# Rescheduling the attention and FFN pipeline: earlier query prefetch on the sync queue, regrouped scalar-engine copies and exponentials, and the output-projection matmul moved among the score units

A Trainium2 kernel in raw Bass, reviewed for correctness before it was run.

## The reference

~~~python
import numpy as np
import jax
import jax.numpy as jnp
def _softmax(x, axis=-1):
    return jax.nn.softmax(x, axis=axis)
def _gelu(x):
    return jax.nn.gelu(x, approximate=True)
def _silu(x):
    return jax.nn.silu(x)
def _sigmoid(x):
    return jax.nn.sigmoid(x)
def _layernorm(x, axis=-1, eps=1e-05):
    m = jnp.mean(x, axis=axis, keepdims=True)
    v = jnp.var(x, axis=axis, keepdims=True)
    return (x - m) / jnp.sqrt(v + eps)
def _scatter_add(tgt, idx, src, axis=0):
    return tgt.at[idx].add(src)
def _segment_sum(src, seg, n):
    return jax.ops.segment_sum(src, seg, n)
kernel_name = 'mk_seq_preln_d1_jaxref_r4_6c3fa7'
def setup_inputs(seed: int=0):
    np.random.seed(seed)
    _w = jnp.asarray
    def _L0_attn_setup():
        import jax, jax.numpy as jnp
        import numpy as np
        WIDTH = 256
        NUM_HEADS = 16
        HEAD_DIM = WIDTH // NUM_HEADS
        WINDOW = 64
        BATCH = 2
        SEQ = 512
        _MIN_LOGITS_VALUE = -1e+30
        key = jax.random.key(seed)
        ks = jax.random.split(key, 6)
        std = 1.0 / np.sqrt(WIDTH)
        x = jax.random.normal(ks[0], (BATCH, SEQ, WIDTH), dtype=jnp.float32)
        Wq = jax.random.normal(ks[1], (WIDTH, WIDTH), dtype=jnp.float32) * std
        Wk = jax.random.normal(ks[2], (HEAD_DIM, WIDTH), dtype=jnp.float32) * std
        Wv = jax.random.normal(ks[3], (HEAD_DIM, WIDTH), dtype=jnp.float32) * std
        Wf = jax.random.normal(ks[4], (WIDTH, WIDTH), dtype=jnp.float32) * std
        bf = jnp.zeros((WIDTH,), dtype=jnp.float32)
        return {'x': x, 'Wq': Wq, 'Wk': Wk, 'Wv': Wv, 'Wf': Wf, 'bf': bf}
    _L0_attn_in = _L0_attn_setup()
    def _L0_ffn_setup():
        import jax, jax.numpy as jnp
        import numpy as np
        ALPHA = 1.0
        key = jax.random.key(seed)
        ks = jax.random.split(key, 7)
        B, S, IN, OUT = (8, 2048, 256, 256)
        RANK, DDIM, UDIM = (4, 100, 50)
        return {'hidden_states': jax.random.normal(ks[0], (B, S, IN), dtype=jnp.float32), 'W': jax.random.normal(ks[1], (OUT, IN), dtype=jnp.float32) * 0.02, 'b': jax.random.normal(ks[2], (OUT,), dtype=jnp.float32) * 0.02, 'lora_down': jax.random.normal(ks[3], (RANK, DDIM), dtype=jnp.float32) * 0.1, 'lora_up': jax.random.normal(ks[4], (UDIM, RANK), dtype=jnp.float32) * 0.1, 'down_aux': jax.random.normal(ks[5], (DDIM, IN), dtype=jnp.float32) * 0.03, 'up_aux': jax.random.normal(ks[6], (OUT, UDIM), dtype=jnp.float32) * 0.03}
    _L0_ffn_in = _L0_ffn_setup()
    _d = {'L0_attn_x': _L0_attn_in['x'], 'L0_attn_Wq': _L0_attn_in['Wq'], 'L0_attn_Wk': _L0_attn_in['Wk'], 'L0_attn_Wv': _L0_attn_in['Wv'], 'L0_attn_Wf': _L0_attn_in['Wf'], 'L0_attn_bf': _L0_attn_in['bf'], 'L0_ffn_W': _L0_ffn_in['W'], 'L0_ffn_b': _L0_ffn_in['b'], 'L0_ffn_lora_down': _L0_ffn_in['lora_down'], 'L0_ffn_lora_up': _L0_ffn_in['lora_up'], 'L0_ffn_down_aux': _L0_ffn_in['down_aux'], 'L0_ffn_up_aux': _L0_ffn_in['up_aux']}
    _x0 = _d['L0_attn_x']
    _d['L0_attn_x'] = jax.random.normal(jax.random.fold_in(jax.random.key(seed), 1), (4, 2048, 256), dtype=_x0.dtype)
    del _x0
    return _d
def reference(L0_attn_x, L0_attn_Wq, L0_attn_Wk, L0_attn_Wv, L0_attn_Wf, L0_attn_bf, L0_ffn_W, L0_ffn_b, L0_ffn_lora_down, L0_ffn_lora_up, L0_ffn_down_aux, L0_ffn_up_aux):
    def _L0_attn_ref(x, Wq, Wk, Wv, Wf, bf):
        import jax, jax.numpy as jnp
        import numpy as np
        WIDTH = 256
        NUM_HEADS = 16
        HEAD_DIM = WIDTH // NUM_HEADS
        WINDOW = 64
        BATCH = 2
        SEQ = 512
        _MIN_LOGITS_VALUE = -1e+30
        b, t, _ = x.shape
        q = (x @ Wq.T).reshape(b, t, NUM_HEADS, HEAD_DIM)
        k = x @ Wk.T
        v = x @ Wv.T
        scale = 1.0 / np.sqrt(HEAD_DIM)
        logits = jnp.einsum('btnh,bsh->bnts', q, k) * scale
        pos = jnp.arange(t)
        mask = jnp.abs(pos[:, None] - pos[None, :]) <= WINDOW
        masked = jnp.where(mask[None, None, :, :], logits, _MIN_LOGITS_VALUE)
        probs = jax.nn.softmax(masked.astype(jnp.float32), axis=-1).astype(logits.dtype)
        out = jnp.einsum('bnts,bsh->btnh', probs, v).reshape(b, t, WIDTH)
        return out @ Wf.T + bf
    def _L0_ffn_ref(hidden_states, W, b, lora_down, lora_up, down_aux, up_aux):
        import jax, jax.numpy as jnp
        import numpy as np
        ALPHA = 1.0
        lilora_weight = up_aux @ (lora_up @ (lora_down @ down_aux))
        base = jnp.einsum('bsi,oi->bso', hidden_states, W) + b
        delta = jnp.einsum('bsi,oi->bso', hidden_states, lilora_weight)
        return base + ALPHA * delta
    x = L0_attn_x
    x = x + _L0_attn_ref(_layernorm(x, axis=-1), L0_attn_Wq, L0_attn_Wk, L0_attn_Wv, L0_attn_Wf, L0_attn_bf)
    x = x + _L0_ffn_ref(_layernorm(x, axis=-1), L0_ffn_W, L0_ffn_b, L0_ffn_lora_down, L0_ffn_lora_up, L0_ffn_down_aux, L0_ffn_up_aux)
    return x
_drawn_inputs = setup_inputs
def setup_inputs(seed=0):
    import zlib
    import numpy as np
    out = dict(_drawn_inputs(seed))
    spreads = {'L0_attn_bf': (0.0, 0.1)}
    factors = {'L0_ffn_b': 2.966,
     'L0_ffn_lora_down': 3.012,
     'L0_ffn_lora_up': 3.366,
     'L0_ffn_down_aux': 3.17,
     'L0_ffn_up_aux': 3.12}
    for name, (base, spread) in spreads.items():
        noise = np.random.default_rng([zlib.crc32(name.encode()), seed]).standard_normal(out[name].shape)
        drawn = base * np.exp(spread * noise) if base else spread * noise
        out[name] = jnp.asarray(drawn.astype(out[name].dtype))
    for name, factor in factors.items():
        out[name] = (out[name] * factor).astype(out[name].dtype)
    return out
~~~

## The kernel before

This version passed the check below.

~~~python
from contextlib import ExitStack
import concourse.bass as bass
from concourse import mybir
F32 = mybir.dt.float32
BF16 = mybir.dt.bfloat16
ALU = mybir.AluOpType
ACT = mybir.ActivationFunctionType
AX = mybir.AxisListType
P = 128
BATCH, SEQ, WIDTH = 4, 2048, 256
HEADS, HD = 16, 16
WINDOW = 64
TOKENS = BATCH * SEQ
TILE = 512
TILES = TOKENS // TILE
TJ = TILE // P
BLOCKS = TOKENS // P
BPS = SEQ // P
GQ = 32
GROUPS = P // GQ
GWIN = GQ + 2 * WINDOW
KWIN = P + 2 * WINDOW
LP = SEQ + 2 * WINDOW
VW = 32
KV = 2 * HD
PARTS = 3
KROWS = 6 * HD
KEDGE = KROWS + 1
KALL = KEDGE + PARTS
KSTORE = PARTS * HD + KALL - KROWS
FC = WIDTH // P
RING = 4
UNITS = 2 * GROUPS
STU = GROUPS + 1
NEG = -1.0e30
EPS = 1e-5
SCALE = HD ** -0.5
DDIM, UDIM, RANK = 100, 50, 4
S_DMAS = PARTS + TJ
K_DMAS = 3
Q_DMAS = 6
def wait(engine, semaphore, value):
    if isinstance(value, int) and value <= 0:
        return
    engine.wait_ge(semaphore, value)
def there(i, n):
    return not isinstance(i, int) or 0 <= i < n
def seen(count):
    return min(count, BLOCKS) if isinstance(count, int) else count
def build(nc, x, wq_t, wkv_t, wf_t, bf_rows, wffn_t, b_rows, down_t, up_t, down_aux, up_aux_t,
          edge_rows, onehot, corners, rem_mask, onehot_cols, ident, ident_b,
          ones_row, out):
    q_scr = nc.dram_tensor("q_scratch", (PARTS, WIDTH, TOKENS), BF16, kind="Internal").ap()
    k_scr = nc.dram_tensor("k_scratch", (KSTORE, BATCH * LP), BF16, kind="Internal").ap()
    v_scr = nc.dram_tensor("v_scratch", (BATCH * LP, VW), F32, kind="Internal").ap()
    ctx = ExitStack()
    with ctx:
        def sb(name, shape, dt=F32):
            return ctx.enter_context(nc.sbuf_tensor(name, shape, dt))
        def sem(name):
            return ctx.enter_context(nc.semaphore(name))
        wq = sb("wq", [P, FC, WIDTH])
        wkv = sb("wkv", [P, FC, KV])
        wf = sb("wf", [P, FC, WIDTH])
        bf_bc = sb("bf_bc", [P, WIDTH])
        b_bc = sb("b_bc", [P, WIDTH])
        wffn = sb("wffn", [P, FC, WIDTH])
        weff = sb("weff", [P, FC, WIDTH])
        downT = sb("downT", [DDIM, RANK])
        upT = sb("upT", [RANK, UDIM])
        daux = sb("daux", [DDIM, WIDTH])
        uauxT = sb("uauxT", [UDIM, WIDTH])
        low1 = sb("low1", [RANK, WIDTH])
        low2 = sb("low2", [UDIM, WIDTH])
        hot = sb("hot", [GQ, P], BF16)
        corner = sb("corner", [GQ, 2, 2, GQ], BF16)
        remm = sb("remm", [GQ, P], BF16)
        hotc = sb("hotc", [GQ, HEADS * GQ], BF16)
        idf = sb("idf", [P, P])
        idb = sb("idb", [P, P], BF16)
        tick = sb("tick", [1, 1])
        ptick = sb("ptick", [1, GROUPS])
        neghalf = sb("neghalf", [P, TJ])
        bdmask = sb("bdmask", [P, GROUPS, VW])
        zero = sb("zero", [P, P])
        xt = sb("xt", [P, 2, TJ, WIDTH])
        st1 = sb("st1", [P, TJ, 6])
        mv1 = sb("mv1", [P, TJ, 2])
        ve1 = sb("ve1", [P, TJ])
        rs1 = sb("rs1", [P, TJ])
        xn = sb("xn", [P, 2, TJ, WIDTH])
        xnT = sb("xnT", [P, 2, FC, TILE])
        qp = sb("qp", [P, 2, PARTS, FC, TILE], BF16)
        qr = sb("qr", [P, FC, TILE])
        kvS = sb("kvS", [P, P])
        kp = sb("kp", [P, 2, PARTS, P], BF16)
        kr = sb("kr", [P, P])
        vn = sb("vn", [P, 2, TJ, VW])
        qin = sb("qin", [KROWS, 2, HEADS, 2 * P], BF16)
        qs = sb("qs", [KALL, RING, GROUPS, HEADS, GQ], BF16)
        ks = sb("ks", [KALL, RING, KWIN], BF16)
        vm = sb("vm", [P, RING, GROUPS + 1, VW])
        vbd = sb("vbd", [P, 2, GROUPS, VW])
        xr = sb("xr", [P, RING, WIDTH])
        mx = sb("mx", [P, 2, 16])
        mp = sb("mp", [P, P // 16, 16], BF16)
        mr = sb("mr", [P, 2, 16])
        mt = sb("mt", [PARTS * 16, 2, P], BF16)
        pm = sb("pm", [P, 2, GROUPS, HEADS * GQ])
        pr = sb("pr", [P, 2, HEADS * GQ])
        ot = sb("ot", [P, HEADS, VW])
        rden = sb("rden", [P, HEADS])
        on = sb("on", [P, WIDTH])
        onT = sb("onT", [P, FC, P])
        x2 = sb("x2", [P, WIDTH])
        st2 = sb("st2", [P, 6])
        mv2 = sb("mv2", [P, 2])
        ve2 = sb("ve2", [P, 1])
        rs2 = sb("rs2", [P, 1])
        x2n = sb("x2n", [P, WIDTH])
        x2nT = sb("x2nT", [P, FC, P])
        x2b = sb("x2b", [P, WIDTH])
        ob = sb("ob", [P, 4, WIDTH])
        bank = [ctx.enter_context(nc.psum_tensor(f"bank{i}", [P, 512], F32)) for i in range(5)]
        qbank = ctx.enter_context(nc.psum_tensor("qbank", [P, FC, 512], F32))
        b7 = ctx.enter_context(nc.psum_tensor("bank7", [P, 512], F32))
        sbank, tbank, pvbank, xtbank, trbank, dbank = bank[0:2], bank[2:4], bank[4], qbank[:, 0], qbank[:, 1], b7
        s_early = sem("s_early")
        s_const = sem("s_const")
        s_set = sem("s_set")
        s_zero = sem("s_zero")
        s_halo = sem("s_halo")
        s_low = sem("s_low")
        s_lowc = sem("s_lowc")
        s_weff = sem("s_weff")
        s_x1 = [sem(f"s_x1_{i}") for i in range(2)]
        s_st1, s_mv1, s_ve1, s_rs1, s_xn = (sem(n) for n in ("s_st1", "s_mv1", "s_ve1", "s_rs1", "s_xn"))
        s_tr1, s_xnT, s_q, s_kv, s_vt = (sem(n) for n in ("s_tr1", "s_xnT", "s_q", "s_kv", "s_vt"))
        s_q1, s_qr, s_q2, s_q3 = (sem(n) for n in ("s_q1", "s_qr", "s_q2", "s_q3"))
        s_kvs, s_k1, s_kr, s_k2, s_k3, s_vn = (sem(n) for n in ("s_kvs", "s_k1", "s_kr", "s_k2", "s_k3", "s_vn"))
        s_stq = [sem(f"s_stq{i}") for i in range(2)]
        s_stv = [sem(f"s_stv{i}") for i in range(2)]
        s_qin = [sem(f"s_qin{i}") for i in range(2)]
        s_qs = sem("s_qs")
        s_k = [sem(f"s_k_{i}") for i in range(RING)]
        s_v = [sem(f"s_v{i}") for i in range(RING)]
        s_xin = [sem(f"s_xin{i}") for i in range(RING // 2)]
        s_m = [sem(f"s_m{i}") for i in range(RING)]
        s_out = [sem(f"s_out{i}") for i in range(2)]
        s_sc, s_mx, s_mp1, s_mr1, s_mp2, s_mr2, s_mp = (sem(n) for n in (
            "s_sc", "s_mx", "s_mp1", "s_mr1", "s_mp2", "s_mr2", "s_mp"))
        s_mtp, s_mt = sem("s_mtp"), sem("s_mt")
        s_stp, s_ex, s_sel, s_vbd = (sem(n) for n in ("s_stp", "s_ex", "s_sel", "s_vbd"))
        s_pv, s_ot, s_rd, s_on = (sem(n) for n in ("s_pv", "s_ot", "s_rd", "s_on"))
        s_ntp, s_onT, s_wf, s_xb, s_x2, s_st2, s_mv2, s_ve2, s_rs2 = (sem(n) for n in (
            "s_ntp", "s_onT", "s_wf", "s_xb", "s_x2", "s_st2", "s_mv2", "s_ve2", "s_rs2"))
        s_x2n, s_xtp, s_x2nT, s_ffn, s_x2b, s_ob = (sem(n) for n in (
            "s_x2n", "s_xtp", "s_x2nT", "s_ffn", "s_x2b", "s_ob"))
        consts = [
            (idf[:], ident), (wkv[:], wkv_t.rearrange("(c p) n -> p c n", p=P)),
            (wq[:], wq_t.rearrange("(c p) n -> p c n", p=P)),
            (wf[:], wf_t.rearrange("(c p) n -> p c n", p=P)), (wffn[:], wffn_t.rearrange("(c p) n -> p c n", p=P)),
            (bf_bc[:], bf_rows), (b_bc[:], b_rows), (downT[:], down_t), (upT[:], up_t), (daux[:], down_aux),
            (uauxT[:], up_aux_t), (hot[:], onehot), (corner[:], corners), (remm[:], rem_mask),
            (hotc[:], onehot_cols), (idb[:], ident_b),
            (qs[KROWS:KEDGE].rearrange("o r g h q -> o (r g h q)"), ones_row),
        ]
        EARLY = 3
        block = ctx.enter_context(nc.Block())
        def p1_loop(engine, step):
            for s in range(-2, 4):
                step(s, s % 2)
            with engine.Fori(2, TILES // 2 - 2) as i:
                for u in range(2):
                    step(2 * i + u, u)
            for s in range(TILES - 4, TILES - 1):
                step(s, s % 2)
        def between(p1, setup, p2):
            p2(-1, 3)
            setup(0)
            p1(TILES - 1, 1)
            p2(0, 0)
            setup(1)
            p1(TILES, 0)
            p2(1, 1)
            setup(2)
        def p2_loop(engine, step):
            for n in range(2, 8):
                step(n, n % 4)
            with engine.Fori(2, BLOCKS // 4 - 1) as t:
                for u in range(4):
                    step(4 * t + u, u)
            for n in range(BLOCKS - 4, BLOCKS + 5):
                step(n, n % 4)
        @block.sync
        def _(sp):
            def load_x(ld, par):
                sp.dma_start(xt[:, par], x[bass.ds(ld * TILE, TILE), :].rearrange("(j p) f -> p j f", p=P)
                             ).then_inc(s_x1[par], 16)
            load_x(0, 0)
            for dst, src in consts[:EARLY]:
                sp.dma_start(dst, src).then_inc(s_early, 16)
            load_x(1, 1)
            for dst, src in consts[EARLY:]:
                sp.dma_start(dst, src).then_inc(s_const, 16)
            def halos():
                sp.wait_ge(s_zero, 1)
                sp.dma_start(k_scr[PARTS * HD:KSTORE, :], edge_rows).then_inc(s_halo, 16)
                for at in (0, WINDOW + SEQ):
                    sp.dma_start(k_scr[0:PARTS * HD, :].rearrange("r (b l) -> r b l", b=BATCH)[:, :, at:at + WINDOW],
                                 zero[0:PARTS * HD, :].bitcast(BF16)).then_inc(s_halo, 16)
                    sp.dma_start(v_scr.rearrange("(b l) c -> l b c", b=BATCH)[at:at + WINDOW],
                                 zero[0:WINDOW, :]).then_inc(s_halo, 16)
            def p1(s, par):
                ld, pj, vt = s + 4, s, s - 1
                if there(ld, TILES):
                    wait(sp, s_xn, ld - 1)
                    load_x(ld, par)
                if there(pj, TILES):
                    wait(sp, s_q3, FC * (pj + 1))
                    for a in range(PARTS):
                        sp.dma_start(q_scr[a, :, bass.ds(pj * TILE, TILE)].rearrange("(c p) t -> p c t", p=P),
                                     qp[:, par, a]).then_inc(s_stq[par], 16)
                    wait(sp, s_k3, pj + 1)
                    at = pj * TILE + (pj // 4) * (LP - SEQ) + WINDOW
                    for j in range(TJ):
                        sp.dma_start(k_scr[0:PARTS * HD, bass.ds(at + j * P, P)].rearrange("(a d) t -> d a t", d=HD),
                                     kp[j * KV:j * KV + HD, par]).then_inc(s_stq[par], 16)
                if there(vt, TILES):
                    wait(sp, s_vn, vt + 1)
                    at = vt * TILE + (vt // 4) * (LP - SEQ) + WINDOW
                    sp.dma_start(v_scr[bass.ds(at, TILE), :].rearrange("(j p) c -> p j c", p=P),
                                 vn[:, 1 - par]).then_inc(s_stv[1 - par], 16)
            def loads(n, u):
                a, vb, xb_ = n, n - 1, n - 2
                if u % 2 == 0 and there(a, BLOCKS):
                    wait(sp, s_qs, GROUPS * (a - 2))
                    row = 0
                    for part, copies in ((0, 3), (1, 2), (2, 1)):
                        for _ in range(copies):
                            sp.dma_start(qin[row:row + HD, u // 2],
                                         q_scr[part, :, bass.ds(a * P, 2 * P)].rearrange("(h d) t -> d h t", d=HD)
                                         ).then_inc(s_qin[u // 2], 16)
                            row += HD
                if there(a, BLOCKS):
                    wait(sp, s_stp, STU * (a - 3))
                    sl = u
                    at = a * P + (a // BPS) * (LP - SEQ)
                    for row, k_row, rows in ((0, 0, 3 * HD), (3 * HD, HD, 2 * HD), (5 * HD, 2 * HD, KSTORE - 2 * HD)):
                        sp.dma_start(ks[row:row + rows, sl], k_scr[k_row:k_row + rows, bass.ds(at, KWIN)]
                                     ).then_inc(s_k[sl], 16)
                if there(vb, BLOCKS):
                    sl = (u - 1) % 4
                    wait(sp, s_pv, vb - 3)
                    at = vb * P + (vb // BPS) * (LP - SEQ)
                    row = v_scr[bass.ds(at, P), :]
                    sp.dma_start(vm[:, sl], bass.AP(row.tensor, row.offset, [[VW, P], [GQ * VW, GROUPS + 1], [1, VW]])
                                 ).then_inc(s_v[sl], 16)
                if u % 2 == 0 and there(xb_, BLOCKS):
                    sl = (u - 2) % 4
                    wait(sp, s_x2, xb_ - 2)
                    sp.dma_start(xr[:, sl:sl + 2], x[bass.ds(xb_ * P, 2 * P), :].rearrange(
                        "(i p) f -> p i f", p=P)).then_inc(s_xin[sl // 2], 16)
            def stores(n, u):
                m, e = n - 2, n - 5
                if there(m, BLOCKS):
                    sl = (u - 2) % 4
                    wait(sp, s_mt, m + 1)
                    sp.dma_start(qs[KEDGE:KALL, sl].rearrange("o g h q -> o (g h q)"), mt[:, u % 2]
                                 ).then_inc(s_m[sl], 16)
                if u % 2 == 0 and there(e, BLOCKS):
                    sl = (u - 6) % 4
                    wait(sp, s_ob, e + 1)
                    sp.dma_start(out[bass.ds((e - 1) * P, 2 * P), :].rearrange("(i p) f -> p i f", p=P),
                                 ob[:, sl:sl + 2]).then_inc(s_out[sl // 2], 16)
            for s in range(-2, 4):
                p1(s, s % 2)
                if s == -2:
                    halos()
            with sp.Fori(2, TILES // 2 - 2) as i:
                for u in range(2):
                    p1(2 * i + u, u)
            p1(TILES - 4, 0)
            sp.wait_ge(s_halo, 16 * 5)
            for par in range(2):
                sp.wait_ge(s_stq[par], 16 * S_DMAS)
                sp.wait_ge(s_stv[par], 16)
            for n in range(3):
                loads(n, n)
                p1(TILES - 3 + n, (n + 1) % 2)
            p1(TILES, 0)
            stores(2, 2)
            for n in range(3, 8):
                if n == 7:
                    for par in range(2):
                        sp.wait_ge(s_stq[par], S_DMAS * 16 * TILES // 2)
                        sp.wait_ge(s_stv[par], 16 * TILES // 2)
                loads(n, n % 4)
                stores(n, n % 4)
            with sp.Fori(2, BLOCKS // 4) as t:
                for u in range(4):
                    loads(4 * t + u, u)
                    stores(4 * t + u, u)
            for n in range(BLOCKS, BLOCKS + 5):
                loads(n, n % 4)
                stores(n, n % 4)
            for par in range(2):
                sp.wait_ge(s_out[par], 16 * BLOCKS // 4)
        @block.tensor
        def _(pe):
            pe.wait_ge(s_early, 16 * EARLY)
            def p1(s, par):
                tr, pj, vt = s + 1, s, s - 1
                def q(h):
                    if there(pj, TILES):
                        wait(pe, s_qr, FC * (pj - 1) + h + 1)
                        for c in range(FC):
                            mm = pe.matmul(qbank[:, h], wq[:, c, h * P:(h + 1) * P], xnT[:, par, c],
                                           start=(c == 0), stop=(c == FC - 1))
                        mm.then_inc(s_q, 1)
                if there(vt, TILES):
                    wait(pe, s_kvs, vt + 1)
                    wait(pe, s_vn, vt)
                    pe.transpose(bank[3][:, 0:P], kvS[:], idf[:]).then_inc(s_vt, 1)
                if there(pj, TILES):
                    wait(pe, s_xnT, (pj + 1) * FC)
                    wait(pe, s_kvs, pj)
                    for c in range(FC):
                        for j in range(TJ):
                            mm = pe.matmul(bank[2][j * KV:(j + 1) * KV, 0:P], wkv[:, c],
                                           xnT[:, par, c, j * P:(j + 1) * P], start=(c == 0), stop=(c == FC - 1),
                                           skip_group_check=True)
                    mm.then_inc(s_kv, 1)
                q(0)
                if there(tr, TILES):
                    wait(pe, s_xn, tr + 1)
                    wait(pe, s_xnT, tr * FC)
                    for c in range(FC):
                        for j in range(TJ):
                            mm = pe.transpose(bank[c][:, j * P:(j + 1) * P],
                                              xn[:, 1 - par, j, c * P:(c + 1) * P], idf[:])
                        mm.then_inc(s_tr1, 1)
                q(1)
            p1_loop(pe, p1)
            def setup(k):
                if k == 0:
                    pe.wait_ge(s_const, 16 * (len(consts) - EARLY))
                    pe.matmul(bank[4][0:RANK, 0:WIDTH], downT[:], daux[:], start=True, stop=True
                              ).then_inc(s_low, 1)
                    pe.wait_ge(s_xnT, FC * TILES)
                elif k == 1:
                    pe.wait_ge(s_lowc, 1)
                    pe.matmul(bank[4][0:UDIM, 0:WIDTH], upT[:], low1[:], start=True, stop=True).then_inc(s_low, 1)
                    pe.wait_ge(s_qr, FC * TILES)
                else:
                    pe.wait_ge(s_lowc, 2)
                    for c in range(FC):
                        mm = pe.matmul(bank[4][:, c * WIDTH:(c + 1) * WIDTH], low2[:, c * P:(c + 1) * P], uauxT[:],
                                       start=True, stop=True)
                    mm.then_inc(s_low, 1)
                    pe.wait_ge(s_vn, TILES)
                    pe.wait_ge(s_weff, 1)
            def scores(n, u, j):
                g, hp = j // 2, j % 2
                tile = sbank[j % 2]
                wait(pe, s_mx, UNITS * n + j - 1)
                for k in range(2):
                    h = 8 * hp + 4 * k
                    pe.matmul(tile[:, k * GWIN:(k + 1) * GWIN], qs[0:KEDGE, u, g, h:h + 4],
                              ks[0:KEDGE, u, g * GQ:g * GQ + GWIN], start=(k == 0), stop=False,
                              skip_group_check=True)
                dst = tile[:, 0:2 * GWIN].rearrange("p (k s c) -> p k s c", k=2, c=GQ)[:, :, 0:5:4, :]
                pe.matmul(dst, hot[:], corner[:], start=False, stop=True, skip_group_check=True).then_inc(s_sc, 1)
            def scores_t(n, u, j):
                tile = tbank[(STU * u + j) % 2]
                if j == 0:
                    wait(pe, s_m[u], 16 * (n // 4 + 1))
                wait(pe, s_ex, STU * n + j - 1)
                if j < GROUPS:
                    pe.matmul(tile[:, :], ks[0:KALL, u, j * GQ:j * GQ + P], qs[0:KALL, u, j],
                              start=True, stop=True).then_inc(s_stp, 1)
                else:
                    for g in range(GROUPS):
                        at = P + g * GQ
                        pe.matmul(tile[g * GQ:(g + 1) * GQ, :], ks[0:KALL, u, at:at + GQ],
                                  qs[0:KALL, u, g], start=True, stop=False,
                                  skip_group_check=True)
                    pe.matmul(tile[:, :], remm[:], hotc[:], start=False, stop=True,
                              skip_group_check=True).then_inc(s_stp, 1)
            def times_v(n, u, last):
                par = u % 2
                if last:
                    wait(pe, s_ex, STU * (n + 1))
                    wait(pe, s_vbd, n + 1)
                    pe.matmul(pvbank[:, :], vbd[:, par].rearrange("p g c -> p (g c)"), pr[:, par],
                              start=False, stop=True, skip_group_check=True).then_inc(s_pv, 1)
                else:
                    wait(pe, s_ot, n)
                    wait(pe, s_v[u], 16 * (n // 4 + 1))
                    wait(pe, s_sel, GROUPS * (n + 1))
                    for g in range(GROUPS):
                        pe.matmul(pvbank[g * VW:(g + 1) * VW, :], vm[:, u, g], pm[:, par, g],
                                  start=True, stop=False, skip_group_check=True)
            def p2(n, u):
                m, c, b, e = n - 1, n - 2, n - 3, n - 4
                um, uc, ub, ue = ((u - k) % 4 for k in (1, 2, 3, 4))
                def s(*units):
                    if there(n, BLOCKS):
                        for j in units:
                            scores(n, u, j)
                def st(j):
                    if there(c, BLOCKS):
                        scores_t(c, uc, j)
                if there(n, BLOCKS):
                    wait(pe, s_qs, GROUPS * (n + 1))
                    wait(pe, s_k[u], 16 * K_DMAS * (n // 4 + 1))
                s(0)
                if there(b, BLOCKS):
                    times_v(b, ub, 0)
                    times_v(b, ub, 1)
                s(1)
                if there(m, BLOCKS):
                    wait(pe, s_mp, m + 1)
                    wait(pe, s_onT, m - 2)
                    pe.transpose(trbank[:, 0:P // 2].bitcast(BF16), mp[:].rearrange("p a c -> p (a c)"),
                                 idb[:]).then_inc(s_mtp, 1)
                if there(e, BLOCKS):
                    wait(pe, s_x2n, e + 1)
                    wait(pe, s_x2nT, e)
                    for k in range(FC):
                        mm = pe.transpose(xtbank[:, k * P:(k + 1) * P], x2n[:, k * P:(k + 1) * P], idf[:])
                    mm.then_inc(s_xtp, 1)
                st(0)
                s(2)
                st(1)
                s(3)
                if there(e, BLOCKS):
                    wait(pe, s_x2nT, e + 1)
                    wait(pe, s_x2, e + 1)
                    for k in range(FC):
                        mm = pe.matmul(dbank[:, 0:WIDTH], x2nT[:, k], weff[:, k], start=(k == 0),
                                       stop=(k == FC - 1))
                    mm.then_inc(s_ffn, 1)
                s(4)
                st(2)
                if there(b, BLOCKS):
                    wait(pe, s_on, b + 1)
                    wait(pe, s_mt, seen(b + 3))
                    for k in range(FC):
                        mm = pe.transpose(trbank[:, k * P:(k + 1) * P], on[:, k * P:(k + 1) * P], idf[:])
                    mm.then_inc(s_ntp, 1)
                st(3)
                s(5, 6)
                if there(b, BLOCKS):
                    wait(pe, s_onT, b + 1)
                    wait(pe, s_ob, b)
                    for k in range(FC):
                        mm = pe.matmul(dbank[:, 0:WIDTH], onT[:, k], wf[:, k], start=(k == 0),
                                       stop=(k == FC - 1))
                    mm.then_inc(s_wf, 1)
                st(4)
                s(7)
            between(p1, setup, p2)
            p2_loop(pe, p2)
        @block.scalar
        def _(act):
            def p1(s, par):
                tr, pj = s + 1, s
                def q1(h):
                    if there(pj, TILES):
                        wait(act, s_q, FC * pj + h + 1)
                        act.copy(qp[:, par, 0, h], qbank[:, h]).then_inc(s_q1, 1)
                if there(pj, TILES):
                    wait(act, s_kv, pj + 1)
                    wait(act, s_vt, pj)
                    wait(act, s_kr, pj)
                    act.copy(kvS[:], bank[2][:, 0:P]).then_inc(s_kvs, 1)
                    wait(act, s_stq[par], S_DMAS * 16 * (pj // 2))
                q1(0)
                if there(pj, TILES):
                    wait(act, s_kvs, pj + 1)
                    act.copy(kp[:, par, 2], kvS[:]).then_inc(s_k1, 1)
                if there(tr, TILES):
                    wait(act, s_q, FC * (tr - 1))
                    for c in range(FC):
                        wait(act, s_tr1, tr * FC + c + 1)
                        act.copy(xnT[:, 1 - par, c], bank[c][:, :]).then_inc(s_xnT, 1)
                if there(pj, TILES):
                    wait(act, s_kr, pj + 1)
                    act.copy(kp[:, par, 1], kr[:]).then_inc(s_k2, 1)
                q1(1)
                if there(pj, TILES):
                    for h in range(FC):
                        wait(act, s_qr, FC * pj + h + 1)
                        act.copy(qp[:, par, 1, h], qr[:, h]).then_inc(s_q2, 1)
            p1_loop(act, p1)
            def setup(k):
                if k == 0:
                    act.wait_ge(s_low, 1)
                    act.copy(low1[:], bank[4][0:RANK, 0:WIDTH]).then_inc(s_lowc, 1)
                elif k == 1:
                    act.wait_ge(s_low, 2)
                    act.copy(low2[:], bank[4][0:UDIM, 0:WIDTH]).then_inc(s_lowc, 1)
            def exps(n, u, j):
                par = u % 2
                wait(act, s_stp, STU * n + j + 1)
                if j == 0:
                    wait(act, s_pv, n - 1)
                dst = pm[:, par, j] if j < GROUPS else pr[:, par]
                act.activation(dst, tbank[(STU * u + j) % 2][:, :], ACT.Exp, scale=SCALE).then_inc(s_ex, 1)
            def p2(n, u):
                m, c, b, e = n - 1, n - 2, n - 3, n - 4
                uc = (u - 2) % 4
                def ex(*units):
                    if there(c, BLOCKS):
                        for j in units:
                            exps(c, uc, j)
                def q_groups(*groups):
                    a, v = n + 1, (u + 1) % 4
                    if there(a, BLOCKS):
                        for g in groups:
                            wait(act, s_qin[v // 2], 16 * Q_DMAS * (a // 4 + 1))
                            wait(act, s_stp, STU * (a - 3))
                            at = (v % 2) * P + g * GQ
                            act.copy(qs[0:KROWS, v, g], qin[:, v // 2, :, at:at + GQ]).then_inc(s_qs, 1)
                q_groups(0, 1)
                if there(m, BLOCKS):
                    wait(act, s_mtp, m + 1)
                    wait(act, s_m[(u - 3) % 4], 16 * ((m - 2) // 4 + 1))
                    act.copy(mt[:, (u - 1) % 2], trbank[0:PARTS * 16, 0:P // 2].bitcast(BF16)).then_inc(s_mt, 1)
                if there(e, BLOCKS):
                    wait(act, s_xtp, e + 1)
                    wait(act, s_ffn, e)
                    act.copy(x2nT[:].rearrange("p c t -> p (c t)"), xtbank[:, 0:WIDTH]).then_inc(s_x2nT, 1)
                ex(0)
                q_groups(2)
                ex(1)
                q_groups(3)
                ex(2)
                if there(b, BLOCKS):
                    wait(act, s_ntp, b + 1)
                    wait(act, s_wf, b)
                    act.copy(onT[:].rearrange("p c t -> p (c t)"), trbank[:, 0:WIDTH]).then_inc(s_onT, 1)
                ex(3, 4)
            between(p1, setup, p2)
            p2_loop(act, p2)
        @block.vector
        def _(dve):
            dve.memset(zero[:], 0.0).then_inc(s_zero, 1)
            dve.memset(neghalf[:], -0.5)
            dve.memset(bdmask[:], 0.0)
            dve.memset(vn[:], 0.0)
            dve.memset(mp[:], 0.0).then_inc(s_set, 1)
            dve.wait_ge(s_set, 1)
            dve.memset(vn[:, :, :, HD:HD + 1], 1.0)
            for g in range(GROUPS):
                last = dve.memset(bdmask[g * GQ:(g + 1) * GQ, g], 1.0)
            last.then_inc(s_set, 1)
            def p1(s, par):
                ln, pj, vt = s + 2, s, s - 1
                if there(ln, TILES):
                    wait(dve, s_x1[par], 16 * (ln // 2 + 1))
                    wait(dve, s_mv1, TJ * ln)
                    for j in range(TJ):
                        dve.bn_stats(st1[:, j], xt[:, par, j]).then_inc(s_st1, 1)
                    wait(dve, s_st1, TJ * (ln + 1))
                    wait(dve, s_xn, ln)
                    dve.memset(tick[:], 0.0)
                    for j in range(TJ):
                        dve.bn_aggr(mv1[:, j], st1[:, j]).then_inc(s_mv1, 1)
                    wait(dve, s_mv1, TJ * (ln + 1))
                    wait(dve, s_rs1, ln)
                    dve.tensor_scalar(ve1[:], mv1[:, :, 1], EPS, None, ALU.add).then_inc(s_ve1, 1)
                def remainder(h):
                    if there(pj, TILES):
                        wait(dve, s_q1, FC * pj + h + 1)
                        wait(dve, s_q3, FC * (pj - 1) + h + 1)
                        dve.tensor_tensor(qr[:, h], qbank[:, h], qp[:, par, 0, h], ALU.subtract
                                          ).then_inc(s_qr, 1)
                remainder(0)
                if there(vt, TILES):
                    wait(dve, s_vt, vt + 1)
                    wait(dve, s_stv[1 - par], 16 * (vt // 2))
                    dve.tensor_copy(vn[:, 1 - par, :, 0:HD],
                                    bank[3][:, 0:P].rearrange("p (j c) -> p j c", c=KV)[:, :, HD:KV]
                                    ).then_inc(s_vn, 1)
                if there(ln, TILES):
                    wait(dve, s_rs1, ln + 1)
                    wait(dve, s_tr1, FC * (ln - 1))
                    for j in range(TJ):
                        last = dve.tensor_scalar(xn[:, par, j], xt[:, par, j], mv1[:, j, 0:1], rs1[:, j:j + 1],
                                                 ALU.subtract, ALU.mult)
                    last.then_inc(s_xn, 1)
                remainder(1)
            p1_loop(dve, p1)
            def setup(k):
                if k == 0:
                    dve.wait_ge(s_const, 16 * (len(consts) - EARLY))
                elif k == 2:
                    dve.wait_ge(s_low, 3)
                    dve.tensor_tensor(weff[:].rearrange("p c n -> p (c n)"), bank[4][:, :],
                                      wffn[:].rearrange("p c n -> p (c n)"), ALU.add).then_inc(s_weff, 1)
            def p2(n, u):
                m, b, e = n - 1, n - 3, n - 4
                par = u % 2
                def mx_(*units):
                    if there(n, BLOCKS):
                        for j in units:
                            wait(dve, s_sc, UNITS * n + j + 1)
                            dve.tensor_reduce(mx[:, par, 2 * j:2 * j + 2],
                                              sbank[j % 2][:, 0:2 * GWIN].rearrange("p (k c) -> p k c", k=2),
                                              AX.X, ALU.max).then_inc(s_mx, 1)
                m_ = mx[:, (u - 1) % 2]
                if there(e, BLOCKS):
                    wait(dve, s_st2, e + 1)
                    dve.memset(tick[:], 0.0)
                    dve.bn_aggr(mv2[:], st2[:]).then_inc(s_mv2, 1)
                if there(m, BLOCKS):
                    wait(dve, s_mx, UNITS * (m + 1))
                    wait(dve, s_mtp, m)
                    dve.tensor_copy(mp[:, 0], m_).then_inc(s_mp1, 1)
                if there(e, BLOCKS):
                    wait(dve, s_mv2, e + 1)
                    dve.tensor_scalar(ve2[:], mv2[:, 1:2], EPS, None, ALU.add).then_inc(s_ve2, 1)
                if there(m, BLOCKS):
                    wait(dve, s_mp1, m + 1)
                    dve.tensor_tensor(mr[:, 0], m_, mp[:, 0], ALU.subtract).then_inc(s_mr1, 1)
                    wait(dve, s_mr1, m + 1)
                    dve.tensor_copy(mp[:, 1], mr[:, 0]).then_inc(s_mp2, 1)
                mx_(0)
                if there(m, BLOCKS):
                    wait(dve, s_mp2, m + 1)
                    dve.tensor_tensor(mp[:, 2], mr[:, 0], mp[:, 1], ALU.subtract).then_inc(s_mp, 1)
                if there(e, BLOCKS):
                    wait(dve, s_rs2, e + 1)
                    wait(dve, s_xtp, e)
                    dve.tensor_scalar(x2n[:], x2[:], mv2[:, 0:1], rs2[:], ALU.subtract, ALU.mult
                                      ).then_inc(s_x2n, 1)
                mx_(1)
                if there(b, BLOCKS):
                    wait(dve, s_pv, b + 1)
                    wait(dve, s_on, b)
                    dve.transpose(ot[:].rearrange("p h c -> p (h c)"), pvbank[:, :]).then_inc(s_ot, 1)
                    wait(dve, s_ot, b + 1)
                    dve.reciprocal(rden[:], ot[:, :, HD]).then_inc(s_rd, 1)
                mx_(2)
                if there(b, BLOCKS):
                    wait(dve, s_rd, b + 1)
                    wait(dve, s_ntp, b)
                    dve.tensor_tensor(on[:].rearrange("p (h d) -> p h d", d=HD), ot[:, :, 0:HD],
                                      rden[:].unsqueeze(2).to_broadcast([P, HEADS, HD]), ALU.mult
                                      ).then_inc(s_on, 1)
                mx_(3)
                if there(e, BLOCKS):
                    wait(dve, s_ffn, e + 1)
                    wait(dve, s_x2b, e + 1)
                    wait(dve, s_out[u % 4 // 2], 16 * (e // 4))
                    dve.tensor_tensor(ob[:, u], dbank[:, 0:WIDTH], x2b[:], ALU.add).then_inc(s_ob, 1)
                mx_(4, 5, 6)
                if there(b, BLOCKS):
                    wait(dve, s_wf, b + 1)
                    wait(dve, s_xb, b + 1)
                    wait(dve, s_x2b, b)
                    dve.tensor_tensor(x2[:], dbank[:, 0:WIDTH], xr[:, (u - 3) % 4], ALU.add).then_inc(s_x2, 1)
                if there(b, BLOCKS):
                    wait(dve, s_x2, b + 1)
                    dve.bn_stats(st2[:], x2[:]).then_inc(s_st2, 1)
                mx_(7)
            between(p1, setup, p2)
            p2_loop(dve, p2)
        @block.gpsimd
        def _(pool):
            pool.wait_ge(s_set, 2)
            def p1(s, par):
                ln, pj = s + 2, s
                if there(ln, TILES):
                    wait(pool, s_ve1, ln + 1)
                    wait(pool, s_xn, ln)
                    pool.tensor_tensor(rs1[:], ve1[:], neghalf[:], ALU.pow).then_inc(s_rs1, 1)
                if there(pj, TILES):
                    wait(pool, s_k1, pj + 1)
                    wait(pool, s_k3, pj)
                    pool.tensor_tensor(kr[:], kvS[:], kp[:, par, 2], ALU.subtract).then_inc(s_kr, 1)
                    wait(pool, s_k2, pj + 1)
                    pool.tensor_tensor(kp[:, par, 0], kr[:], kp[:, par, 1], ALU.subtract).then_inc(s_k3, 1)
                    for h in range(FC):
                        wait(pool, s_q2, FC * pj + h + 1)
                        pool.tensor_tensor(qp[:, par, 2, h], qr[:, h], qp[:, par, 1, h], ALU.subtract
                                           ).then_inc(s_q3, 1)
            p1_loop(pool, p1)
            def setup(k):
                if k == 0:
                    pool.wait_ge(s_const, 16 * (len(consts) - EARLY))
            def p2(n, u):
                c, e = n - 2, n - 4
                uc = (u - 2) % 4
                def select(g):
                    wait(pool, s_ex, STU * c + g + 1)
                    pool.tensor_tensor(ptick[:, g:g + 1], neghalf[0:1, 0:1], neghalf[0:1, 0:1], ALU.add)
                    v = pm[0:GQ, uc % 2, g].rearrange("p (h q) -> p h q", h=HEADS)
                    pool.affine_select(out=v, in_=v, compare_op=ALU.is_ge, fill=0.0, base=0,
                                       pattern=[[0, HEADS], [-1, GQ]], channel_multiplier=1).then_inc(s_sel, 1)
                if there(e, BLOCKS):
                    wait(pool, s_ve2, e + 1)
                    wait(pool, s_x2n, e)
                    pool.tensor_tensor(rs2[:], ve2[:], neghalf[:, 0:1], ALU.pow).then_inc(s_rs2, 1)
                    wait(pool, s_x2, e + 1)
                    wait(pool, s_ob, e)
                    pool.tensor_tensor(x2b[:], x2[:], b_bc[:], ALU.add).then_inc(s_x2b, 1)
                if there(c, BLOCKS):
                    wait(pool, s_v[uc], 16 * (c // 4 + 1))
                    wait(pool, s_pv, c - 1)
                    pool.tensor_tensor(vbd[:, uc % 2], vm[:, uc, GROUPS].unsqueeze(1).to_broadcast([P, GROUPS, VW]),
                                       bdmask[:], ALU.mult).then_inc(s_vbd, 1)
                    wait(pool, s_xin[uc // 2], 16 * (c // 4 + 1))
                    pool.tensor_tensor(xr[:, uc], xr[:, uc], bf_bc[:], ALU.add).then_inc(s_xb, 1)
                    for g in range(GROUPS):
                        select(g)
            between(p1, setup, p2)
            p2_loop(pool, p2)
def kernel(L0_attn_x, L0_attn_Wq, L0_attn_Wk, L0_attn_Wv, L0_attn_Wf, L0_attn_bf, L0_ffn_W, L0_ffn_b,
           L0_ffn_lora_down, L0_ffn_lora_up, L0_ffn_down_aux, L0_ffn_up_aux):
    import ml_dtypes
    import numpy as np
    import concourse.bacc as bacc
    from concourse.bass_utils import run_bass_kernel_spmd
    bf = ml_dtypes.bfloat16
    f = np.float32
    wkv = np.concatenate([np.asarray(L0_attn_Wk), np.asarray(L0_attn_Wv)], axis=0).T
    edge = np.zeros((1 + PARTS, BATCH, LP), f)
    edge[0, :, 0:WINDOW] = NEG
    edge[0, :, WINDOW + SEQ:] = NEG
    edge[1:] = -1.0
    i = np.arange(GQ)
    onehot = np.tile(np.eye(GQ, dtype=f), (1, P // GQ))
    corner = np.zeros((GQ, 2, 2, GQ), f)
    corner[:, :, 0] = np.where(i[None, :] < i[:, None], NEG, 0.0)[:, None, :]
    corner[:, :, 1] = np.where(i[None, :] > i[:, None], NEG, 0.0)[:, None, :]
    rem = np.tile(np.where(i[None, :] > i[:, None], NEG, 0.0), (1, GROUPS))
    data = {
        "x": np.asarray(L0_attn_x).reshape(TOKENS, WIDTH),
        "wq_t": np.asarray(L0_attn_Wq).T, "wkv_t": wkv, "wf_t": np.asarray(L0_attn_Wf).T,
        "bf_rows": np.broadcast_to(np.asarray(L0_attn_bf), (P, WIDTH)),
        "wffn_t": np.asarray(L0_ffn_W).T, "b_rows": np.broadcast_to(np.asarray(L0_ffn_b), (P, WIDTH)),
        "down_t": np.asarray(L0_ffn_lora_down).T, "up_t": np.asarray(L0_ffn_lora_up).T,
        "down_aux": np.asarray(L0_ffn_down_aux), "up_aux_t": np.asarray(L0_ffn_up_aux).T,
        "edge_rows": edge.reshape(1 + PARTS, BATCH * LP).astype(bf),
        "onehot": onehot.astype(bf), "corners": corner.astype(bf), "rem_mask": rem.astype(bf),
        "onehot_cols": np.tile(np.eye(GQ, dtype=f), (1, HEADS)).astype(bf),
        "ident": np.eye(P, dtype=f), "ident_b": np.eye(P, dtype=f).astype(bf),
        "ones_row": np.ones((1, RING * HEADS * P), bf),
    }
    nc = bacc.Bacc("TRN2", target_bir_lowering=False, num_devices=1)
    arrays, args = {}, []
    for name, a in data.items():
        arrays[f"in_{name}"] = a = np.ascontiguousarray(a)
        args.append(nc.dram_tensor(f"in_{name}", a.shape, mybir.dt.from_np(a.dtype), kind="ExternalInput").ap())
    args.append(nc.dram_tensor("out_y", (TOKENS, WIDTH), F32, kind="ExternalOutput").ap())
    build(nc, *args)
    r = run_bass_kernel_spmd(nc, [arrays], core_ids=[0])
    return r.results[0]["out_y"].reshape(BATCH, SEQ, WIDTH)
~~~

## The change

The change shortens the critical path of the per-block pipeline without altering its arithmetic. Query loads are split into `q_load` and issued one block earlier, so the scalar engine can copy all four query groups at the start of a step and run its exponentials in longer runs. The output projection moves between score units 5 and 6, and the vector engine forms `x2` one unit earlier, with `bn_stats` after unit 6. The sync tail is unrolled by four more blocks to keep the prefetch in range, and the tensor engine gets an explicit wait on `s_mt` before it rewrites `trbank`.

~~~diff
--- before.py
+++ after.py
@@ -230,19 +230,22 @@
                     wait(sp, s_vn, vt + 1)
                     at = vt * TILE + (vt // 4) * (LP - SEQ) + WINDOW
                     sp.dma_start(v_scr[bass.ds(at, TILE), :].rearrange("(j p) c -> p j c", p=P),
                                  vn[:, 1 - par]).then_inc(s_stv[1 - par], 16)
-            def loads(n, u):
-                a, vb, xb_ = n, n - 1, n - 2
-                if u % 2 == 0 and there(a, BLOCKS):
+            def q_load(a, u):
+                if there(a, BLOCKS):
                     wait(sp, s_qs, GROUPS * (a - 2))
                     row = 0
                     for part, copies in ((0, 3), (1, 2), (2, 1)):
                         for _ in range(copies):
                             sp.dma_start(qin[row:row + HD, u // 2],
                                          q_scr[part, :, bass.ds(a * P, 2 * P)].rearrange("(h d) t -> d h t", d=HD)
                                          ).then_inc(s_qin[u // 2], 16)
                             row += HD
+            def loads(n, u):
+                a, vb, xb_ = n, n - 1, n - 2
+                if u % 2 == 1:
+                    q_load(n + 1, (u + 1) % 4)
                 if there(a, BLOCKS):
                     wait(sp, s_stp, STU * (a - 3))
                     sl = u
                     at = a * P + (a // BPS) * (LP - SEQ)
@@ -279,30 +282,31 @@
                     halos()
             with sp.Fori(2, TILES // 2 - 2) as i:
                 for u in range(2):
                     p1(2 * i + u, u)
-            p1(TILES - 4, 0)
             sp.wait_ge(s_halo, 16 * 5)
             for par in range(2):
                 sp.wait_ge(s_stq[par], 16 * S_DMAS)
                 sp.wait_ge(s_stv[par], 16)
-            for n in range(3):
-                loads(n, n)
+            q_load(0, 0)
+            for n in range(-1, 3):
                 p1(TILES - 3 + n, (n + 1) % 2)
+                if n < 2:
+                    loads(n + 1, n + 1)
             p1(TILES, 0)
             stores(2, 2)
             for n in range(3, 8):
-                if n == 7:
+                if n == 6:
                     for par in range(2):
                         sp.wait_ge(s_stq[par], S_DMAS * 16 * TILES // 2)
                         sp.wait_ge(s_stv[par], 16 * TILES // 2)
                 loads(n, n % 4)
                 stores(n, n % 4)
-            with sp.Fori(2, BLOCKS // 4) as t:
+            with sp.Fori(2, BLOCKS // 4 - 1) as t:
                 for u in range(4):
                     loads(4 * t + u, u)
                     stores(4 * t + u, u)
-            for n in range(BLOCKS, BLOCKS + 5):
+            for n in range(BLOCKS - 4, BLOCKS + 5):
                 loads(n, n % 4)
                 stores(n, n % 4)
             for par in range(2):
                 sp.wait_ge(s_out[par], 16 * BLOCKS // 4)
@@ -421,8 +425,9 @@
                 s(1)
                 if there(m, BLOCKS):
                     wait(pe, s_mp, m + 1)
                     wait(pe, s_onT, m - 2)
+                    wait(pe, s_mt, m)
                     pe.transpose(trbank[:, 0:P // 2].bitcast(BF16), mp[:].rearrange("p a c -> p (a c)"),
                                  idb[:]).then_inc(s_mtp, 1)
                 if there(e, BLOCKS):
                     wait(pe, s_x2n, e + 1)
@@ -449,16 +454,17 @@
                     for k in range(FC):
                         mm = pe.transpose(trbank[:, k * P:(k + 1) * P], on[:, k * P:(k + 1) * P], idf[:])
                     mm.then_inc(s_ntp, 1)
                 st(3)
-                s(5, 6)
+                s(5)
                 if there(b, BLOCKS):
                     wait(pe, s_onT, b + 1)
                     wait(pe, s_ob, b)
                     for k in range(FC):
                         mm = pe.matmul(dbank[:, 0:WIDTH], onT[:, k], wf[:, k], start=(k == 0),
                                        stop=(k == FC - 1))
                     mm.then_inc(s_wf, 1)
+                s(6)
                 st(4)
                 s(7)
             between(p1, setup, p2)
             p2_loop(pe, p2)
@@ -522,27 +528,23 @@
                             wait(act, s_qin[v // 2], 16 * Q_DMAS * (a // 4 + 1))
                             wait(act, s_stp, STU * (a - 3))
                             at = (v % 2) * P + g * GQ
                             act.copy(qs[0:KROWS, v, g], qin[:, v // 2, :, at:at + GQ]).then_inc(s_qs, 1)
-                q_groups(0, 1)
+                q_groups(0, 1, 2, 3)
                 if there(m, BLOCKS):
                     wait(act, s_mtp, m + 1)
                     wait(act, s_m[(u - 3) % 4], 16 * ((m - 2) // 4 + 1))
                     act.copy(mt[:, (u - 1) % 2], trbank[0:PARTS * 16, 0:P // 2].bitcast(BF16)).then_inc(s_mt, 1)
                 if there(e, BLOCKS):
                     wait(act, s_xtp, e + 1)
                     wait(act, s_ffn, e)
                     act.copy(x2nT[:].rearrange("p c t -> p (c t)"), xtbank[:, 0:WIDTH]).then_inc(s_x2nT, 1)
-                ex(0)
-                q_groups(2)
-                ex(1)
-                q_groups(3)
-                ex(2)
+                ex(0, 1)
                 if there(b, BLOCKS):
                     wait(act, s_ntp, b + 1)
                     wait(act, s_wf, b)
                     act.copy(onT[:].rearrange("p c t -> p (c t)"), trbank[:, 0:WIDTH]).then_inc(s_onT, 1)
-                ex(3, 4)
+                ex(2, 3, 4)
             between(p1, setup, p2)
             p2_loop(act, p2)
         @block.vector
         def _(dve):
@@ -655,14 +657,15 @@
                     wait(dve, s_ffn, e + 1)
                     wait(dve, s_x2b, e + 1)
                     wait(dve, s_out[u % 4 // 2], 16 * (e // 4))
                     dve.tensor_tensor(ob[:, u], dbank[:, 0:WIDTH], x2b[:], ALU.add).then_inc(s_ob, 1)
-                mx_(4, 5, 6)
+                mx_(4, 5)
                 if there(b, BLOCKS):
                     wait(dve, s_wf, b + 1)
                     wait(dve, s_xb, b + 1)
                     wait(dve, s_x2b, b)
                     dve.tensor_tensor(x2[:], dbank[:, 0:WIDTH], xr[:, (u - 3) % 4], ALU.add).then_inc(s_x2, 1)
+                mx_(6)
                 if there(b, BLOCKS):
                     wait(dve, s_x2, b + 1)
                     dve.bn_stats(st2[:], x2[:]).then_inc(s_st2, 1)
                 mx_(7)
~~~

## The check

The check is the build for the chip, then a run in the instruction-level simulator with its race detector on. The run must end, and the outputs must be finite and agree with the reference within bounds. The ways it can end:

A. it passes
B. a data race: two accesses to the same memory (SBUF, PSUM or DRAM) that nothing orders, a PSUM bank conflict among them
C. a semaphore race: a wait that different increments can meet, or an increment or clear that is not ordered with a wait and can change what the wait sees
D. deadlock or hang: instructions wait on each other for ever, whether the build finds the cycle, the simulator stops, or the run times out
E. NaN or inf turns up in an output or on the way
F. wrong values: finite, but they differ from the reference by more than the check allows
G. a read of memory that was never written or still holds another tile's data, or an access out of bounds
H. the build refuses the kernel: no space, an operand or instruction that the hardware rules do not allow, or a check of the builder such as low-precision accumulation
I. the chip stops the program with an error

## The review, before the run

**`trbank`.** This bank deserves the least trust. PE writes the `mp` transpose and later the `on` transpose into it; ACT reads it into `mt` and `onT`.

Before the change, groups 2 and 3 of `q_groups` followed the `mt` copy, so PE's wait on `s_qs` also covered that copy. With `q_groups(0, 1, 2, 3)` first, that cover is gone. From block 0 on, `wait(pe, s_mt, seen(b + 3))` before the `on` transpose still gives the order. At n=2 and n=3 no earlier `on` transpose has run.

The new `wait(pe, s_mt, m)` closes this: m=1 needs 1 and m=2 needs 2. `onT(b-1)` is covered by `wait(pe, s_onT, m - 2)`, since m-2 = b. ACT produces copy m-1 in step n-1, so the wait adds no cycle.

**Other orders once implied by `s_qs`.** All are explicit:
- `tbank` by `s_ex`
- `xtbank` by `s_x2nT`
- `pm` by `s_sel` and `s_pv`

**`qin`.** `q_load(a)` overwrites blocks a-4 and a-3 and waits for `GROUPS * (a - 2)`, which is the last copy of block a-3. Slots: u=1 gives (u+1)%4=2, slot 1; u=3 gives 0, slot 0. Six DMAs add 96, matching `16 * Q_DMAS * (a // 4 + 1)`. The next load on a semaphore follows ACT's wait for the previous one, so increments cannot be confused.

**`qs`.** ACT waits for `STU * (a - 3)`, meaning all five transposed units of block a-4. All four groups use the same wait, so moving groups 2 and 3 forward adds no new dependence.

**Sync start.** The p1/loads order is unchanged: p1(12), loads(0), p1(13), loads(1), p1(14), loads(2), p1(15), p1(16). The parities 0,1,0,1 match. `q_load(0)` and `q_load(2)` move earlier. Both read tokens 0–511, tile 0, already covered by the `s_stq` wait.

`q_load(4)` and `q_load(6)` read tile 1. `q_load(8)`, at n=7, is the first to read tile 2 and follows the full wait, now at n=6. Key block 6 ends at token 959, so n=3..5 stay inside tiles 0 and 1. All p1 stores are issued by p1(16), so the full wait ends.

**Sync tail.** The loop now covers n=8..59, with `q_load` reaching at most a=60. The unrolled part covers 60..68, and `there(64, BLOCKS)` drops the load past the end. Each output semaphore still gets 16 stores, matching the final wait of 256.

**Deadlock, PE against ACT.** `onT` now precedes `ex(2)`. PE's `s_ntp` comes after `st(2)`, which needs only `ex(0)`. `st(3)` needs `ex(1)`, and `st(4)` needs `ex(2)`. No PE instruction ahead of `s_ntp` needs `ex(2)` of the same step.

**Deadlock, PE against DVE.** PE runs s(5), wf, s(6), st(4), s(7). DVE runs mx 4 and 5, x2, mx 6, bn_stats, mx 7. wf needs `s_ob` b, which DVE raises before mx 4. s(6) needs units through 4, and s(7) needs units through 5. mx 6 follows x2, whose `s_wf` is raised before s(6). No cycle.

**Deadlock, SP against ACT.** ACT step n needs `q_load` from SP step n or earlier. SP gets there after the `mt` of ACT step n-2, and its `s_qs` wait is met by step n-3.

**`dbank`, `x2`, `st2`.** ffn waits on `s_x2`, wf waits on `s_ob`, and the `x2` write waits on `s_wf` and `s_x2b`. `bn_stats` keeps its `s_x2` wait, and `bn_aggr` of the previous block was waited through `s_mv2`.

**`sbank`.** Unit j waits for unit j-2. Unit order and counts are unchanged.

**PSUM flags.** The moved wf sits between complete score groups and uses another bank, so it clears no open group.

**`ks`, `vm`, `xr`, `mt`.** Waits and step offsets are unchanged.

**Numerics and build.** Operands, shapes and dtypes are the same, and there are no new buffers or semaphores.

A 0.89, B 0.04, C 0.01, D 0.03, E 0.003, F 0.01, G 0.01, H 0.005, I 0.002

Forecast: A

## The result

The version passed the check.

## An earlier try

An earlier version of this change failed with a data race:

~~~text
PsumBankConflict: PSUM bank conflict (core 0): PE WRITE(qbank) and the earlier Activation READ(qbank) both use PSUM bank 6, partitions 0-31, and nothing orders them: the earlier instruction is Activation instruction #159 and engine PE is only synchronized with Activation instructions through #158. Two engines may not access one 2048-byte PSUM bank within the same 32-partition quadrant at the same time, reads included and whether or not their bytes overlap (here partitions 0-47 on Activation and 0-127 on PE): the bank is one single-ported RAM per partition and the hardware does not arbitrate. On trn2 the NEFF runs to completion and NRT reports TRAINIUM_NC_ERROR_TYPE_PSUM_COLLISION (NRT_EXEC_COMPLETED_WITH_ERR, code 1004), a colliding read can return corrupted data and a colliding Activation or DVE write is mostly dropped; measured for every pairing of a PE write, an Activation read or write and a DVE read or write in one block, clean across quadrants and across banks. Order the two with a semaphore wait, or put them on different banks. (neuron-cc's scheduler fences such pairs, in a pass concourse does not run; Tile serializes the accesses to each PSUM bank.)
[cut]
~~~

From that version to this one:

~~~diff
--- before.py
+++ after.py
@@ -426,6 +426,7 @@
                 if there(m, BLOCKS):
                     wait(pe, s_mp, m + 1)
                     wait(pe, s_onT, m - 2)
+                    wait(pe, s_mt, m)
                     pe.transpose(trbank[:, 0:P // 2].bitcast(BF16), mp[:].rearrange("p a c -> p (a c)"),
                                  idb[:]).then_inc(s_mtp, 1)
                 if there(e, BLOCKS):
~~~

## Which parts matter

Each of these was run through the same check:

- the change without its part at lines 283 to 294 (from `p1(TILES - 4, 0)`) of the kernel before: deadlocked ("DeadlockException: Deadlock detected! / simulate(): machine quiescent with 10 timeline(s) still parked — deadlock: /   core 0 I-1036: parked on SemWait { wait: SyncWait { sync_type: semaphore, id: 136, ant_name: Some("s_qs"), wait_mode: sem_ge_imm, wait_value: Some(4), wait_reg: None }, receive_overhead_ns: 12 }")
- the change without its part at lines 425 to 461 (from `pe.transpose(trbank[:, 0:P // 2].bitcast(BF16), mp[:].rearrange("p a c`) of the kernel before: failed with a data race ("PsumBankConflict: PSUM bank conflict (core 0): PE WRITE(qbank) and the earlier Activation READ(qbank) both use PSUM bank 6, partitions 0-31, and nothing orders them: the earlier instruction is Activation instruction #159 and engine PE is only synchronized with Activation instructions through #158. Two engines may not access one 2048-byte PSUM bank within the same 32-partition quadrant at the same time, reads included and whether or not their bytes overlap (here partitions 0-47 on Activation and 0-127 on PE): the bank is one single-ported RAM per partitio")

## Why

**`trbank`.** This is `qbank[:, 1]`, one PSUM bank. PE writes two transposes into it and ACT copies each out. ACT's read is `trbank[0:PARTS * 16, 0:P // 2]`, which is the 48 partitions in the earlier try's report.

The grouping `q_groups(0, 1, 2, 3)` is what exposed it. In the kernel before, two of the four `s_qs` increments came after the `mt` copy in the same ACT step, so PE's `wait(pe, s_qs, GROUPS * (n + 1))` also proved that copy done. With all four in front, the wait ends one instruction short.

The report's numbers fit a count of ACT's compute instructions from 1:
- Sixteen tiles of nine copies make 144.
- `low1` and `low2` add two.
- Four query copies each for blocks 0, 1 and 2 add twelve, which gives 158.
- The next is the `mt` copy of block 0, #159. PE's colliding write is then the `mp` transpose at n=2.

By reading, m=1 alone was open. At m=2, `times_v` of block 0 stands before the transpose in PE's step and waits for `s_ex` at 5, which ACT raises after the `mt` copy of block 1 in the same step. From m=3, `wait(pe, s_onT, m - 2)` is at least 1 as well. ACT makes that `onT` after the `mt` copy of block m-1 in the same step.

`wait(pe, s_mt, m)` closes it. The earlier try differs from this version by that line alone. The run without the part at lines 425 to 461 gives the same report.

**First query load.** `loads` now fetches queries only on odd u, for n+1, so nothing in it fetches block 0. `q_load(0, 0)` does.

Without the part at lines 283 to 294, ACT in `p2(-1, 3)` waits for 96 on `s_qin[0]`. On PE, `p2(0, 0)` comes after its `p1` of tile 15 and waits for `s_qs` at 4. That is the parked wait in the report, since `q_load` asks only for 0, 8, 16 and so on.

On SP the next load into that slot is `q_load(4, 0)`, inside `loads(3, 3)`. That lies behind the stores of tile 15. Those stores need ACT's `p1` of tile 15, which comes after ACT's parked step. By this reading PE waits for ACT, ACT for SP, and SP for ACT.

**Loop bound.** Inside `Fori`, `there` returns true for any non-integer index. The loop therefore has to stop at n=59, where the prefetch reaches block 60. With the old bound, n=63 would load block 64, past the 8192 columns of `q_scr` (by reading, not run). In the unrolled tail `there(64, BLOCKS)` drops it.

**New orders, read for cycles:**
- ACT makes `onT` before `ex(2)`. PE's `on` transpose follows `st(2)`, which needs only `ex(0)`. Putting `onT` before `ex(0)` would close a cycle (not run).
- PE issues `wf` after `s(5)`, and DVE forms `x2` after `mx_(4, 5)`. `s(6)` needs units through 4 and `s(7)` needs units through 5, so neither waits on `x2`.

**`qin` reuse.** `wait(sp, s_qs, GROUPS * (a - 2))` covers blocks a-4 and a-3, the pair being overwritten.

**Not settled.** Both left-out runs removed several edits at once, so the moved `wf` and the `n == 6` edit have no run of their own. By reading, `n == 7` would also do, because that wait stands before `loads(7, 3)`, which holds the first load from tile 2, `q_load(8, 0)` (not run). No run shows what the reordering gains in time.

## On a chip

The simulator pass gives no chip timing, so whether the new order is faster on trn2 is open; nothing shown settles it. The Trainium skill's page "ScalarE: Activation LUTs" measures `exp` as up to 165 ULP off on hardware; nothing shown measures agreement with the reference on a chip.

## The review in hindsight

The forecast was right, and the deciding step was the `trbank` paragraph. It saw that "PE's wait on `s_qs` also covered that copy" before the change and no longer did after it. It took n=2 and n=3 as the open steps and answered both with `wait(pe, s_mt, m)`; by reading, n=3 was already covered, since `times_v` waits there for `s_ex` at 5 before the transpose. The earlier try's report and one left-out run show the same bank and the same pair of engines.

Two places were thinner. For the other orders once implied by `s_qs` it wrote "All are explicit" and named the semaphores without counts. The conclusion stood, but that is the class of loss that sank the earlier try, so each deserved numbers.

On the start it noted that `q_load(0)` moved earlier. It did not say that this is the only load that can release ACT's first wait on `s_qin[0]`, which by reading is where the deadlock of the other left-out run began. The argument about the full store wait was correct, but it did not notice that the old position `n == 7` would cover `q_load(8)` as well.

## What to carry to other kernels

When work is moved ahead of another instruction on the same engine, list what the moved instruction's semaphore used to prove about its neighbours, and find or add a direct wait for each, above all in the first steps, where steady-state waits still ask for zero. Order PSUM by bank and quadrant, since two engines' accesses to one bank within the same quadrant conflict whether or not their bytes overlap, as the earlier try's report states. When a load becomes a prefetch for a later block, check what loads the very first block: without that load the consumers parked for ever.
